# A change to a kernel

A Trainium2 kernel in Tile for eight cores. Each change is traced through the code before it is run; then its result is given, and at the end why.

## The inputs

From the reference program:

~~~python
kernel_name = 'mk_conv_seq_d2_conv_nchw1024_d26d3c'
~~~

The reference program's inputs, by name, type and shape, before any split over the cores:

~~~text
x: bfloat16 [2, 1024, 64, 64]
L0_conv_w1: bfloat16 [256, 1024, 1, 1]
L0_conv_g1: bfloat16 [256]
L0_conv_b1: bfloat16 [256]
L0_conv_m1: bfloat16 [256]
L0_conv_v1: bfloat16 [256]
L0_conv_w_off: bfloat16 [18, 256, 3, 3]
L0_conv_b_off: bfloat16 [18]
L0_conv_w2: bfloat16 [256, 256, 3, 3]
L0_conv_g2: bfloat16 [256]
L0_conv_b2: bfloat16 [256]
L0_conv_m2: bfloat16 [256]
L0_conv_v2: bfloat16 [256]
L0_conv_w3: bfloat16 [1024, 256, 1, 1]
L0_conv_g3: bfloat16 [1024]
L0_conv_b3: bfloat16 [1024]
L0_conv_m3: bfloat16 [1024]
L0_conv_v3: bfloat16 [1024]
L1_conv_Wt: bfloat16 [512, 1024]
L1_conv_Wp: bfloat16 [512, 1024]
L1_conv_Wg: bfloat16 [512, 1024]
L1_conv_Wz: bfloat16 [1024, 512]
L1_conv_gn_w: bfloat16 [1024]
L1_conv_gn_b: bfloat16 [1024]
~~~

## The kernel

This version passes the check below.

~~~python
import math
import concourse.bass as bass
import concourse.tile as tile
from concourse import mybir
from concourse.libnrt import PhysicalAddress, get_dma_mask_from_physical, logical_to_physical_core_id
from concourse.masks import make_identity
BF = mybir.dt.bfloat16
F32 = mybir.dt.float32
I32 = mybir.dt.int32
U32 = mybir.dt.uint32
ALU = mybir.AluOpType
AF = mybir.ActivationFunctionType
GROUPS = [list(range(8))]
P = 128
NB = 2
GAMMA = 1e-4
NPIECE = 4
def input_shard_spec():
    return {}
def kernel(tc, ins, outs):
    nc = tc.nc
    out = outs[0]
    x = ins["x"].rearrange("b c h w -> b c (h w)")
    pid = nc.partition_id()
    beta = math.exp(-2.0 * GAMMA)
    a2 = [(2.0 * GAMMA) ** o / math.factorial(o) * beta for o in range(3)]
    NTOT = 1024.0 * 4096.0
    T = [nc.dram_tensor(f"T{b}", [4096, 512], BF) for b in range(NB)]
    OG = [nc.dram_tensor("OG0", [8 * P, 4096], BF), nc.dram_tensor("OG1", [1024, 4096], BF)]
    with (
        nc.allow_non_contiguous_dma(reason="halo rows and small vectors"),
        tc.sbuf_pool(name="const", bufs=1) as cp,
        tc.sbuf_pool(name="act", bufs=2) as ap_,
        tc.sbuf_pool(name="one", bufs=1) as op_,
        tc.sbuf_pool(name="g", bufs=8) as gp,
        tc.sbuf_pool(name="small", bufs=2) as sp,
        tc.psum_pool(name="ps", bufs=3) as pp,
        tc.psum_pool(name="pst", bufs=1) as ptp,
        tc.psum_pool(name="psd", bufs=2) as pdp,
        tc.psum_pool(name="psc", bufs=1) as pcp,
    ):
        xt = [ap_.tile([P, 8, 640], BF, name=f"xt{b}", tag="xt") for b in range(NB)]
        par = cp.tile([64, P], BF, name="par")
        PCOL = {}
        row = 0
        order = ("g1", "b1", "m1", "v1", "g2", "b2", "m2", "v2", "g3", "b3", "m3", "v3", "gn_w", "gn_b")
        for nme in order:
            full = ("L1_conv_" if nme.startswith("gn") else "L0_conv_") + nme
            n = ins[full].shape[0] // P
            PCOL[nme] = (row, n, full)
            row += n
        assert row == 64
        def load_par(names, eng):
            for nme in names:
                r, n, full = PCOL[nme]
                eng.dma_start(out=par[r:r + n, :], in_=ins[full].rearrange("(n p) -> n p", p=P))
        load_par(order[:4], nc.scalar)
        w1n = [op_.tile([P, 1024], BF, name=f"w1n{o}") for o in range(2)]
        for o in range(2):
            nc.sync.dma_start(out=w1n[o][:], in_=ins["L0_conv_w1"].rearrange("o c a b -> o (c a b)")[o * P:(o + 1) * P, :])
        def load_x(b, n):
            xs = x[b].rearrange("(t p) s -> p t s", p=P)
            for i in range(n):
                t = slice(i * 8 // n, (i + 1) * 8 // n)
                nc.sync.dma_start(out=xt[b][:, t, 64:576], in_=xs[:, t, bass.ds(pid * 512, 512)])
            nc.sync.dma_start(out=xt[b][:, :, 0:64], in_=xs[:, :, bass.ds(((pid * 8 + 63) % 64) * 64, 64)])
            nc.sync.dma_start(out=xt[b][:, :, 576:640], in_=xs[:, :, bass.ds(((pid * 8 + 8) % 64) * 64, 64)])
        load_x(0, 2)
        load_par(order[4:], nc.gpsimd)
        boff = cp.tile([P, 18], BF, name="boff")
        nc.scalar.dma_start(out=boff[:], in_=ins["L0_conv_b_off"][:].partition_broadcast(P))
        woffn = cp.tile([18, 2304], BF, name="woffn")
        nc.scalar.dma_start(out=woffn[:], in_=ins["L0_conv_w_off"].rearrange("o c a b -> o (c a b)"))
        load_x(1, 1)
        shard = op_.tile([P, 3, 4, P], BF, name="shard")
        for i, nme in enumerate(("Wp", "Wg", "Wt")):
            nc.sync.dma_start(out=shard[:, i], in_=ins["L1_conv_" + nme].rearrange("(m p) c -> p m c", p=P)[:, :, bass.ds(pid * P, P)])
        shz = op_.tile([P, 512], BF, name="shz")
        nc.sync.dma_start(out=shz[:], in_=ins["L1_conv_Wz"][bass.ds(pid * P, P), :])
        sh3 = op_.tile([P, 256], BF, name="sh3")
        nc.sync.dma_start(out=sh3[:], in_=ins["L0_conv_w3"].rearrange("o c a b -> o (c a b)")[bass.ds(pid * P, P), :])
        w2n = [op_.tile([P, 2304], BF, name=f"w2n{o}") for o in range(2)]
        for o in range(2):
            nc.sync.dma_start(out=w2n[o][:], in_=ins["L0_conv_w2"].rearrange("o c a b -> o (c a b)")[o * P:(o + 1) * P, :])
        ident = cp.tile([P, P], BF, name="ident")
        make_identity(nc, ident[:])
        onesb = cp.tile([P, 1], BF, name="onesb")
        nc.vector.memset(onesb[:], 1.0)
        ones = cp.tile([P, P], F32, name="ones")
        nc.vector.memset(ones[:], 1.0)
        tab = cp.tile([P, 24], F32, name="tab")
        nc.vector.memset(tab[:, 0:16], 1.0)
        nc.vector.memset(tab[:, 0:1], 0.0)
        nc.vector.memset(tab[:, 15:16], 0.0)
        for i in range(8):
            nc.vector.memset(tab[:, 16 + i:17 + i], float(8 * i))
        mine = cp.tile([P, 3], F32, name="mine")
        for i in range(3):
            nc.vector.tensor_copy(mine[:, i:i + 1], tab[:, bass.ds(pid + 8 * i, 1)])
        pi = cp.tile([P, 1], I32, name="pi")
        nc.gpsimd.iota(pi[:], [[0, 1]], base=0, channel_multiplier=1)
        pq = cp.tile([P, 2], I32, name="pq")
        nc.vector.tensor_scalar(pq[:, 0:1], pi[:], 4, None, op0=ALU.arith_shift_right)
        nc.vector.tensor_scalar(pq[:, 1:2], pi[:], 15, None, op0=ALU.bitwise_and)
        yb = cp.tile([P, 1], F32, name="yb")
        xb = cp.tile([P, 1], F32, name="xb")
        nc.vector.tensor_copy(yb[:], pq[:, 0:1])
        nc.vector.tensor_add(yb[:], yb[:], mine[:, 2:3])
        nc.vector.tensor_copy(xb[:], pq[:, 1:2])
        base = cp.tile([P, 4, 9, 2], F32, name="base")
        for j in range(4):
            nc.vector.tensor_copy(base[:, j].rearrange("p k c -> p (k c)"), boff[:])
            for k in range(9):
                nc.vector.tensor_scalar(base[:, j, k, 0:1], base[:, j, k, 0:1], yb[:, 0:1], float(k // 3 - 1), op0=ALU.add, op1=ALU.add)
            xj = sp.tile([P, 1], F32, name="xj")
            nc.vector.tensor_scalar(xj[:], xb[:], 4.0, float(j), op0=ALU.mult, op1=ALU.add)
            for k in range(9):
                nc.vector.tensor_scalar(base[:, j, k, 1:2], base[:, j, k, 1:2], xj[:, 0:1], float(k % 3 - 1), op0=ALU.add, op1=ALU.add)
        flip = [0]
        def evac(dst, src, eng=None):
            if eng is None:
                flip[0] ^= 1
                eng = "v" if flip[0] else "s"
            if eng == "v":
                nc.vector.tensor_copy(dst, src)
            else:
                nc.scalar.copy(dst, src)
        parT = cp.tile([P, 64], F32, name="parT")
        def pc(nme):
            r, n, _ = PCOL[nme]
            return parT[:, r:r + n]
        sc, bi = {}, {}
        def par_cols(lo, hi, stages):
            pt_ = ptp.tile([P, 8, P], BF, name="tp", tag="tp")
            nc.tensor.transpose(pt_[:, 0, :hi], par[0:hi, :], ident[0:hi, 0:hi])
            nc.vector.tensor_copy(parT[:, lo:hi], pt_[:, 0, lo:hi])
            for s, n in stages:
                t_ = cp.tile([P, n], F32, name="sc" + s)
                b_ = cp.tile([P, n], F32, name="bi" + s)
                nc.vector.tensor_scalar(t_[:], pc("v" + s), 1e-5, None, op0=ALU.add)
                nc.scalar.sqrt(t_[:], t_[:])
                nc.vector.reciprocal(t_[:], t_[:])
                nc.vector.tensor_mul(t_[:], t_[:], pc("g" + s))
                nc.vector.tensor_mul(b_[:], pc("m" + s), t_[:])
                nc.vector.tensor_sub(b_[:], pc("b" + s), b_[:])
                sc[s], bi[s] = t_, b_
        par_cols(0, 8, (("1", 2),))
        def transposes(dst, srcs, eng=None):
            pt = ptp.tile([P, 8, P], BF, name="tp", tag="tp")
            m = srcs[0].shape[0]
            for i, s in enumerate(srcs):
                nc.tensor.transpose(pt[:, i, :m], s, ident[:m, :m])
            evac(dst, pt[:, :len(srcs), :m], eng)
        w1T = cp.tile([P, 8, 256], BF, name="w1T")
        for o in range(2):
            transposes(w1T[:, :, o * P:(o + 1) * P], [w1n[o][:, k * P:(k + 1) * P] for k in range(8)])
        X = [op_.tile([P, 3, 2, 10, 64], BF, name=f"X{b}", tag=f"X{b}") for b in range(NB)]
        S = [op_.tile([P, 4, 2, 256], BF, name=f"S{b}") for b in range(NB)]
        woffT = cp.tile([P, 2, 9, 18], BF, name="woffT")
        WC = [op_.tile([P, 4, 9, 4], F32, name=f"WC{b}") for b in range(NB)]
        IDX = [op_.tile([P, 4, 9], I32, name=f"IDX{b}") for b in range(NB)]
        w2T = cp.tile([P, 2, 9, 256], BF, name="w2T")
        WS = op_.tile([P, 2304], BF, name="WS")
        WB = op_.tile([P, 8, 2304], BF, name="WB")
        rs = cp.tile([P, 8], F32, name="rs")
        h2 = [op_.tile([P, 2, 512], BF, name=f"h2_{b}") for b in range(NB)]
        x1 = [op_.tile([P, 8, 512], BF, name=f"x1_{b}") for b in range(NB)]
        tsb = [op_.tile([P, 4, 512], BF, name=f"t{b}") for b in range(NB)]
        AR = {}
        for key in ("a0", "z0", "a1", "z1"):
            AR[key] = (cp.tile([P, 4], F32, name="ars" + key), cp.tile([2, 8, 4], F32, name="ard" + key))
        shared = [T[0][:, :], T[1][:, :], WB[:], OG[0][:, :], OG[1][:, :]] + [AR[k][1][:] for k in AR]
        with tc.collective(replica_groups=GROUPS, shared_outs=shared, sems=8 + NPIECE) as cc:
            SEM = dict(zip(["T0", "T1", "W", "a0", "z0", "a1", "z1", "o0"] + [f"o1_{i}" for i in range(NPIECE)], cc.sems))
            def conv1(b):
                nc.vector.memset(X[b][:, 0, :, :, 0:1], 0.0)
                nc.vector.memset(X[b][:, 2, :, :, 63:64], 0.0)
                pss = {}
                for i, (h, o) in enumerate(((0, 0), (0, 1), (1, 0), (1, 1))):
                    pss[h, o] = pp.tile([P, 512], F32, name="ps", tag="ps") if i < 3 or b else pdp.tile([P, 512], F32, name="pd1", tag="pd")
                for k in range(8):
                    for h, o in pss:
                        nc.tensor.matmul(pss[h, o][:, :320], w1T[:, k, o * P:(o + 1) * P], xt[b][:, k, h * 320:(h + 1) * 320], start=(k == 0), stop=(k == 7))
                for h, o in pss:
                    dst, src = X[b][:, 1, o, 5 * h:5 * h + 5, :], pss[h, o][:, :320].rearrange("p (r w) -> p r w", w=64)
                    if o or b:
                        nc.scalar.activation(dst, src, AF.Relu, bias=bi["1"][:, o:o + 1], scale=sc["1"][:, o:o + 1])
                    else:
                        nc.vector.tensor_scalar(dst, src, sc["1"][:, o:o + 1], bi["1"][:, o:o + 1], op0=ALU.mult, op1=ALU.add)
                        nc.vector.tensor_scalar(dst, dst, 0.0, None, op0=ALU.max)
                nc.vector.tensor_scalar(X[b][:, 1, :, 0, :], X[b][:, 1, :, 0, :], mine[:, 0:1], None, op0=ALU.mult)
                nc.vector.tensor_scalar(X[b][:, 1, :, 9, :], X[b][:, 1, :, 9, :], mine[:, 1:2], None, op0=ALU.mult)
            def shifts(b):
                for o in range(2):
                    nc.vector.tensor_copy(X[b][:, 0, o, :, 1:64], X[b][:, 1, o, :, 0:63])
                    nc.vector.tensor_copy(X[b][:, 2, o, :, 0:63], X[b][:, 1, o, :, 1:64])
            def px(b, o, dy, dx, j):
                return X[b][:, 1 + dx, o, 1 + dy:9 + dy, :].rearrange("p r (q j) -> p j (r q)", j=4)[:, j]
            def tsource(b):
                for jj in range(2):
                    pt = ptp.tile([P, 8, P], BF, name="tp", tag="tp")
                    for j in range(2):
                        for dy in range(2):
                            for o in range(2):
                                nc.tensor.transpose(pt[:, j * 4 + dy * 2 + o, :], px(b, o, dy, 0, 2 * jj + j), ident[:])
                    evac(S[b][:, 2 * jj:2 * jj + 2].rearrange("p j d c -> p (j d c)"), pt[:].rearrange("p a c -> p (a c)"))
            Tv = [T[b][:, :].rearrange("(R q j) f -> R q (j f)", j=4, R=8) for b in range(NB)]
            def send_T(b, lo, hi):
                return cc.remote_dma_broadcast_einops(Tv[b][:, lo:hi, :], S[b][lo:hi].rearrange("p j d c -> p (j d c)"), remote_sem=SEM[f"T{b}"], repeat="R p f -> S R p f")
            def send_W(lo, hi):
                return cc.remote_dma_broadcast_einops(WB[lo:hi], WS[lo:hi], remote_sem=SEM["W"], repeat="R p f -> S p R f")
            def offsets(b):
                po = pp.tile([P, 512], F32, name="ps", tag="ps")
                for j in range(4):
                    i = 0
                    for k in range(9):
                        for o in range(2):
                            nc.tensor.matmul(po[:, j * 18:(j + 1) * 18], px(b, o, k // 3 - 1, k % 3 - 1, j), woffT[:, o, k, :], start=(i == 0), stop=(i == 17))
                            i += 1
                v = nc.vector
                Pt = sp.tile([P, 72], F32, name="Pt")
                v.tensor_add(Pt[:], po[:, :72], base[:].rearrange("p j k c -> p (j k c)"))
                Q = sp.tile([P, 72], F32, name="Q")
                v.tensor_scalar(Q[:], Pt[:], 0.0, 63.0, op0=ALU.max, op1=ALU.min)
                Qi = sp.tile([P, 72], I32, name="Qi")
                v.tensor_copy(Qi[:], Q[:])
                F = sp.tile([P, 72], F32, name="F")
                v.tensor_copy(F[:], Qi[:])
                C = sp.tile([P, 72], F32, name="C")
                v.tensor_tensor(C[:], F[:], Q[:], op=ALU.is_gt)
                v.tensor_sub(F[:], F[:], C[:])
                v.tensor_scalar(F[:], F[:], 62.0, None, op0=ALU.min)
                D = sp.tile([P, 72], F32, name="Dl")
                v.tensor_sub(D[:], Pt[:], F[:])
                W2 = sp.tile([P, 2, 72], F32, name="W2")
                for i in range(2):
                    v.tensor_scalar(C[:], D[:], -1.0, 1.0 + i, op0=ALU.mult, op1=ALU.add)
                    v.scalar_tensor_tensor(W2[:, i], D[:], 1.0 - i, C[:], op0=ALU.add, op1=ALU.min)
                    v.tensor_scalar(W2[:, i], W2[:, i], 0.0, None, op0=ALU.max)
                Wv = W2[:].rearrange("p i (n c) -> p i n c", c=2)
                WCv = WC[b][:].rearrange("p j k q -> p (j k) q")
                for dx in range(2):
                    for dy in range(2):
                        v.tensor_mul(WCv[:, :, dx * 2 + dy], Wv[:, dy, :, 0], Wv[:, dx, :, 1])
                Fv = F[:].rearrange("p (n c) -> p n c", c=2)
                FI = sp.tile([P, 36], F32, name="FI")
                v.scalar_tensor_tensor(FI[:], Fv[:, :, 0], 64.0, Fv[:, :, 1], op0=ALU.mult, op1=ALU.add)
                v.tensor_copy(IDX[b][:].rearrange("p j k -> p (j k)"), FI[:])
            def prep_shard():
                for i in range(3):
                    transposes(WS[:, i * 512:(i + 1) * 512].rearrange("p (m q) -> p m q", q=P), [shard[:, i, m] for m in range(4)])
                transposes(WS[:, 1536:2048].rearrange("p (m q) -> p m q", q=P), [shz[:, k * P:(k + 1) * P] for k in range(4)])
                transposes(WS[:, 2048:2304].rearrange("p (m q) -> p m q", q=P), [sh3[:, k * P:(k + 1) * P] for k in range(2)])
            def prep_w2(o):
                wv = w2n[o][:].rearrange("q (c k) -> q k c", k=9)
                for c in range(2):
                    transposes(w2T[:, c, 0:8, o * P:(o + 1) * P], [wv[:, k, c * P:(c + 1) * P] for k in range(8)])
                    transposes(w2T[:, c, 8:9, o * P:(o + 1) * P], [wv[:, 8, c * P:(c + 1) * P]])
            def small_allreduce(part, n, key):
                p1 = pp.tile([P, 512], F32, name="ps", tag="ps")
                nc.tensor.matmul(p1[:, :n], ones[:], part, start=True, stop=True)
                src, dst = AR[key]
                nc.vector.memset(src[:], 0.0)
                nc.vector.tensor_copy(src[:, :n], p1[:, :n])
                inc = cc.remote_dma_broadcast_einops(dst[:], src[0:2], remote_sem=SEM[key], repeat="R p f -> S p R f")
                cc.wait_inc(SEM[key], inc, acquire=[dst[:]])
                p2 = pp.tile([P, 512], F32, name="ps", tag="ps")
                nc.tensor.matmul(p2[:, :32], ones[0:1, :], dst[0:1].rearrange("p r f -> p (r f)"), start=True, stop=True)
                res = sp.tile([P, 4], F32, name="arr" + key)
                nc.vector.reduce_sum(res[:], p2[:, :32].rearrange("p (r f) -> p f r", f=4), axis=mybir.AxisListType.X)
                return res
            def deform(b):
                Tg = T[b][:, :]
                pcv = [pcp.tile([P, 512], F32, name=f"pc{o}") for o in range(2)]
                for k in range(9):
                    pd = [pdp.tile([P, 512], F32, name=f"pd{c}", tag="pd") for c in range(2)]
                    for j in range(4):
                        G = gp.tile([P, 1024], BF, name="G")
                        nc.gpsimd.indirect_dma_start(out=G[:], out_offset=None, in_=Tg, in_offset=bass.IndirectOffsetOnAxis(ap=IDX[b][:, j, k:k + 1].bitcast(U32), axis=0))
                        D = gp.tile([P, 4, P], BF, name="D", bufs=4)
                        for q in range(4):
                            nc.vector.tensor_scalar(D[:, q, :], ident[:], WC[b][:, j, k, q:q + 1], None, op0=ALU.mult)
                        for c in range(2):
                            for q in range(4):
                                nc.tensor.matmul(pd[c][:, j * P:(j + 1) * P], G[:, q * 256 + c * P:q * 256 + (c + 1) * P], D[:, q, :], start=(q == 0), stop=(q == 3))
                    for c in range(2):
                        sm = gp.tile([P, 512], BF, name="sm", bufs=4)
                        evac(sm[:].rearrange("p (q j) -> p j q", j=4), pd[c][:].rearrange("p (j q) -> p j q", j=4), "s")
                        for o in range(2):
                            nc.tensor.matmul(pcv[o][:], w2T[:, c, k, o * P:(o + 1) * P], sm[:], start=(k == 0 and c == 0), stop=(k == 8 and c == 1))
                    yield
                for o in range(2):
                    nc.scalar.activation(h2[b][:, o, :], pcv[o][:], AF.Relu, bias=bi["2"][:, o:o + 1], scale=sc["2"][:, o:o + 1])
            def conv3(b, m):
                ps = pp.tile([P, 512], F32, name="ps", tag="ps")
                for c in range(2):
                    nc.tensor.matmul(ps[:], WB[:, m, 2048 + c * P:2048 + (c + 1) * P], h2[b][:, c, :], start=(c == 0), stop=(c == 1))
                tm = sp.tile([P, 512], F32, name="tm")
                nc.vector.scalar_tensor_tensor(tm[:], ps[:], sc["3"][:, m:m + 1], xt[b][:, m, 64:576], op0=ALU.mult, op1=ALU.add)
                nc.scalar.activation(x1[b][:, m, :], tm[:], AF.Relu, bias=bi["3"][:, m:m + 1])
            def proj(b, w, m):
                ps = pp.tile([P, 512], F32, name="ps", tag="ps")
                for k in range(8):
                    nc.tensor.matmul(ps[:], WB[:, k, w * 512 + m * P:w * 512 + (m + 1) * P], x1[b][:, k, :], start=(k == 0), stop=(k == 7))
                return ps
            acc, cof, SB = {}, {}, {}
            ysb, zsb = {}, {}
            def attm(b, m):
                if m == 0:
                    acc[b] = sp.tile([P, 3, 4], F32, name="acc")
                g_ps = proj(b, 1, m)
                g = sp.tile([P, 512], F32, name="gs")
                nc.scalar.activation(g[:], g_ps[:], AF.Copy, accum_out=acc[b][:, 0, m:m + 1])
                p_ps = proj(b, 0, m)
                pg = sp.tile([P, 512], F32, name="pg")
                nc.vector.scalar_tensor_tensor(pg[:], p_ps[:], 1.0, g[:], op0=ALU.mult, op1=ALU.mult, accum_out=acc[b][:, 1, m:m + 1])
                nc.vector.scalar_tensor_tensor(g[:], p_ps[:], 1.0, pg[:], op0=ALU.mult, op1=ALU.mult, accum_out=acc[b][:, 2, m:m + 1])
            def attsum(b):
                part = sp.tile([P, 3], F32, name="part")
                nc.vector.reduce_sum(part[:], acc[b][:], axis=mybir.AxisListType.X)
                c = small_allreduce(part[:], 3, f"a{b}")
                for i in range(3):
                    nc.vector.tensor_scalar(c[:, i:i + 1], c[:, i:i + 1], a2[i], None, op0=ALU.mult)
                cof[b] = c
            def tproj(b, m):
                ps = proj(b, 2, m)
                nc.scalar.copy(tsb[b][:, m, :], ps[:])
            def ystage(b):
                c = cof[b]
                ysb[b] = op_.tile([P, 4, 512], BF, name=f"y{b}", tag=f"X{b}")
                zsb[b] = ap_.tile([P, 8, 512], BF, name=f"z{b}", tag="xt")
                for m in range(4):
                    u = sp.tile([P, 512], F32, name="u")
                    nc.vector.tensor_scalar(u[:], tsb[b][:, m, :], c[:, 2:3], c[:, 1:2], op0=ALU.mult, op1=ALU.add)
                    nc.vector.tensor_mul(ysb[b][:, m, :], u[:], tsb[b][:, m, :])
            stt, mvt = {}, {}
            def zm(b, m):
                if m == 0:
                    stt[b] = sp.tile([P, 8, 6], F32, name="st")
                    mvt[b] = sp.tile([P, 8, 2], F32, name="mv")
                ps = pp.tile([P, 512], F32, name="ps", tag="ps")
                for k in range(4):
                    nc.tensor.matmul(ps[:], WB[:, m, 1536 + k * P:1536 + (k + 1) * P], ysb[b][:, k, :], start=(k == 0), stop=(k == 3))
                nc.scalar.copy(zsb[b][:, m, :], ps[:])
                nc.vector.bn_stats(stt[b][:, m, :], ps[:])
                nc.vector.bn_aggr(mvt[b][:, m, :], stt[b][:, m, :])
            def zstats(b):
                mv, c = mvt[b], cof[b]
                v = nc.vector
                zb = sp.tile([P, 8], F32, name="zb")
                v.tensor_scalar(zb[:], rs[:], c[:, 0:1], None, op0=ALU.mult)
                mb = sp.tile([P, 8], F32, name="mb")
                v.tensor_add(mb[:], mv[:, :, 0], zb[:])
                sq = sp.tile([P, 8], F32, name="sq")
                v.tensor_mul(sq[:], mb[:], mb[:])
                v.tensor_add(sq[:], sq[:], mv[:, :, 1])
                part = sp.tile([P, 2], F32, name="part2")
                v.reduce_sum(part[:, 0:1], mb[:], axis=mybir.AxisListType.X)
                v.reduce_sum(part[:, 1:2], sq[:], axis=mybir.AxisListType.X)
                r = small_allreduce(part[:], 2, f"z{b}")
                v.tensor_scalar(r[:, 0:2], r[:, 0:2], 512.0 / NTOT, None, op0=ALU.mult)
                var = sp.tile([P, 1], F32, name="var")
                v.tensor_mul(var[:], r[:, 0:1], r[:, 0:1])
                v.tensor_sub(var[:], r[:, 1:2], var[:])
                v.tensor_scalar(var[:], var[:], 0.0, 1e-5, op0=ALU.max, op1=ALU.add)
                nc.scalar.sqrt(var[:], var[:])
                v.reciprocal(var[:], var[:])
                s = sp.tile([P, 8], F32, name="s")
                v.tensor_scalar(s[:], pc("gn_w"), var[:, 0:1], None, op0=ALU.mult)
                B = sp.tile([P, 8], F32, name="B")
                v.tensor_scalar(B[:], zb[:], r[:, 0:1], None, op0=ALU.subtract)
                v.tensor_mul(B[:], B[:], s[:])
                v.tensor_add(B[:], B[:], pc("gn_b"))
                SB[b] = (s, B)
            def final(b, m):
                s, B = SB[b]
                zz = sp.tile([P, 512], BF, name="zz")
                nc.scalar.activation(zz[:], zsb[b][:, m, :], AF.Identity, bias=B[:, m:m + 1], scale=s[:, m:m + 1])
                nc.vector.tensor_add(zsb[b][:, m, :], zz[:], x1[b][:, m, :])
            conv1(0)
            tsource(0)
            tinc = send_T(0, 0, P)
            cc.wait_inc(SEM["T0"], tinc, acquire=[T[0][:, :]])
            shifts(0)
            for o in range(2):
                wv = woffn[:].rearrange("q (c k) -> q k c", k=9)
                transposes(woffT[:, o, 0:8, :], [wv[:, k, o * P:(o + 1) * P] for k in range(8)])
                transposes(woffT[:, o, 8:9, :], [wv[:, 8, o * P:(o + 1) * P]])
            offsets(0)
            par_cols(8, 64, (("2", 2), ("3", 8)))
            prep_w2(0)
            prep_w2(1)
            def side0():
                conv1(1)
                tsource(1)
                shifts(1)
                yield
                offsets(1)
                yield
                inc = 0
                for i in range(0, 8, 2):
                    inc += send_T(1, i * 16, i * 16 + 16)
                    inc += send_T(1, i * 16 + 16, i * 16 + 32)
                    yield
                cc.wait_inc(SEM["T1"], inc, acquire=[T[1][:, :]])
                prep_shard()
                inc = 0
                for i in range(8):
                    inc += send_W(i * 16, i * 16 + 16)
                    if i % 3 == 2:
                        yield
                cc.wait_inc(SEM["W"], inc, acquire=[WB[:]])
                prs = pp.tile([P, 512], F32, name="ps", tag="ps")
                for m in range(8):
                    for k in range(4):
                        nc.tensor.matmul(prs[:, m:m + 1], WB[:, m, 1536 + k * P:1536 + (k + 1) * P], onesb[:], start=(k == 0), stop=(k == 3))
                nc.vector.tensor_copy(rs[:], prs[:, 0:8])
                yield
            def post(b):
                for m in range(8):
                    conv3(b, m)
                    if m % 4 == 3:
                        yield
                for m in range(4):
                    attm(b, m)
                    yield
                attsum(b)
                for m in range(4):
                    tproj(b, m)
                    if m % 2:
                        yield
                ystage(b)
                for m in range(8):
                    zm(b, m)
                    if m % 4 == 3:
                        yield
                zstats(b)
                yield
            def weave(main, side):
                for _ in main:
                    next(side, None)
                for _ in side:
                    pass
            weave(deform(0), side0())
            weave(deform(1), post(0))
            for m in range(8):
                final(0, m)
            inc = cc.remote_dma_broadcast_einops(OG[0][:, :], zsb[0][:].rearrange("p m f -> p (m f)"), remote_sem=SEM["o0"], repeat="R p f -> S (R p) f")
            cc.wait_inc(SEM["o0"], inc, acquire=[OG[0][:, :]])
            ov = out[0].rearrange("(m p) h w -> p m (h w)", p=P)
            for r in range(8):
                nc.sync.dma_start(out=ov[:, :, r * 512:(r + 1) * 512], in_=OG[0][r * P:(r + 1) * P, :].rearrange("p (m f) -> p m f", m=8))
            for _ in post(1):
                pass
            for m in range(8):
                final(1, m)
            MP = 8 // NPIECE
            OGv = OG[1].rearrange("(m p) s -> p m s", p=P)
            for arm in tc.SwitchCoreId([mybir.EngineType.Pool], n=512):
                rank = arm.logical % 8
                pas = logical_to_physical_core_id(arm.logical, arm.node_id_4, trn_type="TRN2")
                pad = logical_to_physical_core_id(arm.logical - rank, arm.node_id_4, trn_type="TRN2")
                dst = PhysicalAddress.from_phys(pad)
                mask = get_dma_mask_from_physical(pas, pad)
                free = [e for e in range(16) if mask >> e & 1][:8]
                for i in range(NPIECE):
                    cc.remote_dma(OGv[:, i * MP:(i + 1) * MP, rank * 512:(rank + 1) * 512], zsb[1][:, i * MP:(i + 1) * MP, :], remote_sem=SEM[f"o1_{i}"], pid=dst.pnc, routing_id=arm.pa.rid, dma_engine_mask=sum(1 << e for e in free))
                if rank == 0:
                    for i in range(NPIECE):
                        cc.wait_inc(SEM[f"o1_{i}"], 64, acquire=[OGv[:, i * MP:(i + 1) * MP, :]])
            o1 = out[1].rearrange("(m p) h w -> p m (h w)", p=P)
            with tc.If(pid == 0):
                for i in range(NPIECE):
                    nc.sync.dma_start(out=o1[:, i * MP:(i + 1) * MP, :], in_=OGv[:, i * MP:(i + 1) * MP, :])
~~~

## The check

Each version is built for the chip and then run in the instruction-level simulator with its race detector on. The run must end, and the outputs must be finite and agree with the reference within bounds. A version can fail by a data race, a semaphore race, a deadlock, NaN or inf, wrong values, a read of memory that it has not written, or a refusal by the build. The simulator fills memory that was never written with NaN and refuses most reads of bytes that still belong to an earlier tile. Tile gives a tile its slot at its first write; tiles of one tag take their slots in the order in which the code first writes them, while other ready work may be reordered; a deadlock over slots is found when the kernel is built.

## Change 1, to the kernel above

~~~diff
--- before.py
+++ after.py
@@ -26,7 +26,7 @@
     a2 = [(2.0 * GAMMA) ** o / math.factorial(o) * beta for o in range(3)]
     NTOT = 1024.0 * 4096.0
     T = [nc.dram_tensor(f"T{b}", [4096, 512], BF) for b in range(NB)]
-    OG = [nc.dram_tensor("OG0", [8 * P, 4096], BF), nc.dram_tensor("OG1", [1024, 4096], BF)]
+    OG = [nc.dram_tensor(f"OG{b}", [1024, 4096], BF) for b in range(NB)]
     with (
         nc.allow_non_contiguous_dma(reason="halo rows and small vectors"),
         tc.sbuf_pool(name="const", bufs=1) as cp,
@@ -39,6 +39,12 @@
         tc.psum_pool(name="psd", bufs=2) as pdp,
         tc.psum_pool(name="psc", bufs=1) as pcp,
     ):
+        ident = cp.tile([P, P], BF, name="ident")
+        make_identity(nc, ident[:])
+        onesb = cp.tile([P, 1], BF, name="onesb")
+        nc.vector.memset(onesb[:], 1.0)
+        ones = cp.tile([P, P], F32, name="ones")
+        nc.vector.memset(ones[:], 1.0)
         xt = [ap_.tile([P, 8, 640], BF, name=f"xt{b}", tag="xt") for b in range(NB)]
         par = cp.tile([64, P], BF, name="par")
         PCOL = {}
@@ -82,12 +88,6 @@
         w2n = [op_.tile([P, 2304], BF, name=f"w2n{o}") for o in range(2)]
         for o in range(2):
             nc.sync.dma_start(out=w2n[o][:], in_=ins["L0_conv_w2"].rearrange("o c a b -> o (c a b)")[o * P:(o + 1) * P, :])
-        ident = cp.tile([P, P], BF, name="ident")
-        make_identity(nc, ident[:])
-        onesb = cp.tile([P, 1], BF, name="onesb")
-        nc.vector.memset(onesb[:], 1.0)
-        ones = cp.tile([P, P], F32, name="ones")
-        nc.vector.memset(ones[:], 1.0)
         tab = cp.tile([P, 24], F32, name="tab")
         nc.vector.memset(tab[:, 0:16], 1.0)
         nc.vector.memset(tab[:, 0:1], 0.0)
@@ -97,25 +97,27 @@
         mine = cp.tile([P, 3], F32, name="mine")
         for i in range(3):
             nc.vector.tensor_copy(mine[:, i:i + 1], tab[:, bass.ds(pid + 8 * i, 1)])
-        pi = cp.tile([P, 1], I32, name="pi")
-        nc.gpsimd.iota(pi[:], [[0, 1]], base=0, channel_multiplier=1)
-        pq = cp.tile([P, 2], I32, name="pq")
-        nc.vector.tensor_scalar(pq[:, 0:1], pi[:], 4, None, op0=ALU.arith_shift_right)
-        nc.vector.tensor_scalar(pq[:, 1:2], pi[:], 15, None, op0=ALU.bitwise_and)
-        yb = cp.tile([P, 1], F32, name="yb")
-        xb = cp.tile([P, 1], F32, name="xb")
-        nc.vector.tensor_copy(yb[:], pq[:, 0:1])
-        nc.vector.tensor_add(yb[:], yb[:], mine[:, 2:3])
-        nc.vector.tensor_copy(xb[:], pq[:, 1:2])
-        base = cp.tile([P, 4, 9, 2], F32, name="base")
-        for j in range(4):
-            nc.vector.tensor_copy(base[:, j].rearrange("p k c -> p (k c)"), boff[:])
-            for k in range(9):
-                nc.vector.tensor_scalar(base[:, j, k, 0:1], base[:, j, k, 0:1], yb[:, 0:1], float(k // 3 - 1), op0=ALU.add, op1=ALU.add)
-            xj = sp.tile([P, 1], F32, name="xj")
-            nc.vector.tensor_scalar(xj[:], xb[:], 4.0, float(j), op0=ALU.mult, op1=ALU.add)
-            for k in range(9):
-                nc.vector.tensor_scalar(base[:, j, k, 1:2], base[:, j, k, 1:2], xj[:, 0:1], float(k % 3 - 1), op0=ALU.add, op1=ALU.add)
+        def offset_base():
+            pi = cp.tile([P, 1], I32, name="pi")
+            nc.gpsimd.iota(pi[:], [[0, 1]], base=0, channel_multiplier=1)
+            pq = cp.tile([P, 2], I32, name="pq")
+            nc.vector.tensor_scalar(pq[:, 0:1], pi[:], 4, None, op0=ALU.arith_shift_right)
+            nc.vector.tensor_scalar(pq[:, 1:2], pi[:], 15, None, op0=ALU.bitwise_and)
+            yb = cp.tile([P, 1], F32, name="yb")
+            xb = cp.tile([P, 1], F32, name="xb")
+            nc.vector.tensor_copy(yb[:], pq[:, 0:1])
+            nc.vector.tensor_add(yb[:], yb[:], mine[:, 2:3])
+            nc.vector.tensor_copy(xb[:], pq[:, 1:2])
+            base = cp.tile([P, 4, 9, 2], F32, name="base")
+            for j in range(4):
+                nc.vector.tensor_copy(base[:, j].rearrange("p k c -> p (k c)"), boff[:])
+                for k in range(9):
+                    nc.vector.tensor_scalar(base[:, j, k, 0:1], base[:, j, k, 0:1], yb[:, 0:1], float(k // 3 - 1), op0=ALU.add, op1=ALU.add)
+                xj = sp.tile([P, 1], F32, name="xj")
+                nc.vector.tensor_scalar(xj[:], xb[:], 4.0, float(j), op0=ALU.mult, op1=ALU.add)
+                for k in range(9):
+                    nc.vector.tensor_scalar(base[:, j, k, 1:2], base[:, j, k, 1:2], xj[:, 0:1], float(k % 3 - 1), op0=ALU.add, op1=ALU.add)
+            return base
         flip = [0]
         def evac(dst, src, eng=None):
             if eng is None:
@@ -160,8 +162,11 @@
         WC = [op_.tile([P, 4, 9, 4], F32, name=f"WC{b}") for b in range(NB)]
         IDX = [op_.tile([P, 4, 9], I32, name=f"IDX{b}") for b in range(NB)]
         w2T = cp.tile([P, 2, 9, 256], BF, name="w2T")
-        WS = op_.tile([P, 2304], BF, name="WS")
-        WB = op_.tile([P, 8, 2304], BF, name="WB")
+        WS = {}
+        WB = {}
+        for g_, w_ in (("A", 1280), ("B", 1024)):
+            WS[g_] = op_.tile([P, w_], BF, name="WS" + g_)
+            WB[g_] = op_.tile([P, 8, w_], BF, name="WB" + g_)
         rs = cp.tile([P, 8], F32, name="rs")
         h2 = [op_.tile([P, 2, 512], BF, name=f"h2_{b}") for b in range(NB)]
         x1 = [op_.tile([P, 8, 512], BF, name=f"x1_{b}") for b in range(NB)]
@@ -169,9 +174,9 @@
         AR = {}
         for key in ("a0", "z0", "a1", "z1"):
             AR[key] = (cp.tile([P, 4], F32, name="ars" + key), cp.tile([2, 8, 4], F32, name="ard" + key))
-        shared = [T[0][:, :], T[1][:, :], WB[:], OG[0][:, :], OG[1][:, :]] + [AR[k][1][:] for k in AR]
-        with tc.collective(replica_groups=GROUPS, shared_outs=shared, sems=8 + NPIECE) as cc:
-            SEM = dict(zip(["T0", "T1", "W", "a0", "z0", "a1", "z1", "o0"] + [f"o1_{i}" for i in range(NPIECE)], cc.sems))
+        shared = [T[0][:, :], T[1][:, :], WB["A"][:], WB["B"][:], OG[0][:, :], OG[1][:, :]] + [AR[k][1][:] for k in AR]
+        with tc.collective(replica_groups=GROUPS, shared_outs=shared, sems=8 + 2 * NPIECE) as cc:
+            SEM = dict(zip(["T0", "T1", "WA", "WB", "a0", "z0", "a1", "z1"] + [f"o{b}_{i}" for b in range(NB) for i in range(NPIECE)], cc.sems))
             def conv1(b):
                 nc.vector.memset(X[b][:, 0, :, :, 0:1], 0.0)
                 nc.vector.memset(X[b][:, 2, :, :, 63:64], 0.0)
@@ -207,8 +212,8 @@
             Tv = [T[b][:, :].rearrange("(R q j) f -> R q (j f)", j=4, R=8) for b in range(NB)]
             def send_T(b, lo, hi):
                 return cc.remote_dma_broadcast_einops(Tv[b][:, lo:hi, :], S[b][lo:hi].rearrange("p j d c -> p (j d c)"), remote_sem=SEM[f"T{b}"], repeat="R p f -> S R p f")
-            def send_W(lo, hi):
-                return cc.remote_dma_broadcast_einops(WB[lo:hi], WS[lo:hi], remote_sem=SEM["W"], repeat="R p f -> S p R f")
+            def send_W(g_, lo, hi):
+                return cc.remote_dma_broadcast_einops(WB[g_][lo:hi], WS[g_][lo:hi], remote_sem=SEM["W" + g_], repeat="R p f -> S p R f")
             def offsets(b):
                 po = pp.tile([P, 512], F32, name="ps", tag="ps")
                 for j in range(4):
@@ -247,16 +252,17 @@
                 v.scalar_tensor_tensor(FI[:], Fv[:, :, 0], 64.0, Fv[:, :, 1], op0=ALU.mult, op1=ALU.add)
                 v.tensor_copy(IDX[b][:].rearrange("p j k -> p (j k)"), FI[:])
             def prep_shard():
-                for i in range(3):
-                    transposes(WS[:, i * 512:(i + 1) * 512].rearrange("p (m q) -> p m q", q=P), [shard[:, i, m] for m in range(4)])
-                transposes(WS[:, 1536:2048].rearrange("p (m q) -> p m q", q=P), [shz[:, k * P:(k + 1) * P] for k in range(4)])
-                transposes(WS[:, 2048:2304].rearrange("p (m q) -> p m q", q=P), [sh3[:, k * P:(k + 1) * P] for k in range(2)])
+                transposes(WS["A"][:, 0:256].rearrange("p (m q) -> p m q", q=P), [sh3[:, k * P:(k + 1) * P] for k in range(2)])
+                for i in range(2):
+                    transposes(WS["A"][:, 256 + i * 512:768 + i * 512].rearrange("p (m q) -> p m q", q=P), [shard[:, i, m] for m in range(4)])
+                transposes(WS["B"][:, 0:512].rearrange("p (m q) -> p m q", q=P), [shard[:, 2, m] for m in range(4)])
+                transposes(WS["B"][:, 512:1024].rearrange("p (m q) -> p m q", q=P), [shz[:, k * P:(k + 1) * P] for k in range(4)])
             def prep_w2(o):
                 wv = w2n[o][:].rearrange("q (c k) -> q k c", k=9)
                 for c in range(2):
                     transposes(w2T[:, c, 0:8, o * P:(o + 1) * P], [wv[:, k, c * P:(c + 1) * P] for k in range(8)])
                     transposes(w2T[:, c, 8:9, o * P:(o + 1) * P], [wv[:, 8, c * P:(c + 1) * P]])
-            def small_allreduce(part, n, key):
+            def small_send(part, n, key):
                 p1 = pp.tile([P, 512], F32, name="ps", tag="ps")
                 nc.tensor.matmul(p1[:, :n], ones[:], part, start=True, stop=True)
                 src, dst = AR[key]
@@ -264,6 +270,8 @@
                 nc.vector.tensor_copy(src[:, :n], p1[:, :n])
                 inc = cc.remote_dma_broadcast_einops(dst[:], src[0:2], remote_sem=SEM[key], repeat="R p f -> S p R f")
                 cc.wait_inc(SEM[key], inc, acquire=[dst[:]])
+            def small_total(key):
+                dst = AR[key][1]
                 p2 = pp.tile([P, 512], F32, name="ps", tag="ps")
                 nc.tensor.matmul(p2[:, :32], ones[0:1, :], dst[0:1].rearrange("p r f -> p (r f)"), start=True, stop=True)
                 res = sp.tile([P, 4], F32, name="arr" + key)
@@ -294,36 +302,38 @@
             def conv3(b, m):
                 ps = pp.tile([P, 512], F32, name="ps", tag="ps")
                 for c in range(2):
-                    nc.tensor.matmul(ps[:], WB[:, m, 2048 + c * P:2048 + (c + 1) * P], h2[b][:, c, :], start=(c == 0), stop=(c == 1))
+                    nc.tensor.matmul(ps[:], WB["A"][:, m, c * P:(c + 1) * P], h2[b][:, c, :], start=(c == 0), stop=(c == 1))
                 tm = sp.tile([P, 512], F32, name="tm")
                 nc.vector.scalar_tensor_tensor(tm[:], ps[:], sc["3"][:, m:m + 1], xt[b][:, m, 64:576], op0=ALU.mult, op1=ALU.add)
                 nc.scalar.activation(x1[b][:, m, :], tm[:], AF.Relu, bias=bi["3"][:, m:m + 1])
             def proj(b, w, m):
                 ps = pp.tile([P, 512], F32, name="ps", tag="ps")
                 for k in range(8):
-                    nc.tensor.matmul(ps[:], WB[:, k, w * 512 + m * P:w * 512 + (m + 1) * P], x1[b][:, k, :], start=(k == 0), stop=(k == 7))
+                    nc.tensor.matmul(ps[:], WB[w[0]][:, k, w[1] + m * P:w[1] + (m + 1) * P], x1[b][:, k, :], start=(k == 0), stop=(k == 7))
                 return ps
             acc, cof, SB = {}, {}, {}
             ysb, zsb = {}, {}
             def attm(b, m):
                 if m == 0:
                     acc[b] = sp.tile([P, 3, 4], F32, name="acc")
-                g_ps = proj(b, 1, m)
+                g_ps = proj(b, ("A", 768), m)
                 g = sp.tile([P, 512], F32, name="gs")
                 nc.scalar.activation(g[:], g_ps[:], AF.Copy, accum_out=acc[b][:, 0, m:m + 1])
-                p_ps = proj(b, 0, m)
+                p_ps = proj(b, ("A", 256), m)
                 pg = sp.tile([P, 512], F32, name="pg")
                 nc.vector.scalar_tensor_tensor(pg[:], p_ps[:], 1.0, g[:], op0=ALU.mult, op1=ALU.mult, accum_out=acc[b][:, 1, m:m + 1])
                 nc.vector.scalar_tensor_tensor(g[:], p_ps[:], 1.0, pg[:], op0=ALU.mult, op1=ALU.mult, accum_out=acc[b][:, 2, m:m + 1])
             def attsum(b):
                 part = sp.tile([P, 3], F32, name="part")
                 nc.vector.reduce_sum(part[:], acc[b][:], axis=mybir.AxisListType.X)
-                c = small_allreduce(part[:], 3, f"a{b}")
+                small_send(part[:], 3, f"a{b}")
+            def attfin(b):
+                c = small_total(f"a{b}")
                 for i in range(3):
                     nc.vector.tensor_scalar(c[:, i:i + 1], c[:, i:i + 1], a2[i], None, op0=ALU.mult)
                 cof[b] = c
             def tproj(b, m):
-                ps = proj(b, 2, m)
+                ps = proj(b, ("B", 0), m)
                 nc.scalar.copy(tsb[b][:, m, :], ps[:])
             def ystage(b):
                 c = cof[b]
@@ -333,6 +343,12 @@
                     u = sp.tile([P, 512], F32, name="u")
                     nc.vector.tensor_scalar(u[:], tsb[b][:, m, :], c[:, 2:3], c[:, 1:2], op0=ALU.mult, op1=ALU.add)
                     nc.vector.tensor_mul(ysb[b][:, m, :], u[:], tsb[b][:, m, :])
+            def row_sums():
+                prs = pp.tile([P, 512], F32, name="ps", tag="ps")
+                for m in range(8):
+                    for k in range(4):
+                        nc.tensor.matmul(prs[:, m:m + 1], WB["B"][:, m, 512 + k * P:512 + (k + 1) * P], onesb[:], start=(k == 0), stop=(k == 3))
+                nc.vector.tensor_copy(rs[:], prs[:, 0:8])
             stt, mvt = {}, {}
             def zm(b, m):
                 if m == 0:
@@ -340,15 +356,17 @@
                     mvt[b] = sp.tile([P, 8, 2], F32, name="mv")
                 ps = pp.tile([P, 512], F32, name="ps", tag="ps")
                 for k in range(4):
-                    nc.tensor.matmul(ps[:], WB[:, m, 1536 + k * P:1536 + (k + 1) * P], ysb[b][:, k, :], start=(k == 0), stop=(k == 3))
+                    nc.tensor.matmul(ps[:], WB["B"][:, m, 512 + k * P:512 + (k + 1) * P], ysb[b][:, k, :], start=(k == 0), stop=(k == 3))
                 nc.scalar.copy(zsb[b][:, m, :], ps[:])
                 nc.vector.bn_stats(stt[b][:, m, :], ps[:])
                 nc.vector.bn_aggr(mvt[b][:, m, :], stt[b][:, m, :])
-            def zstats(b):
+            zbt = {}
+            def zsend(b):
                 mv, c = mvt[b], cof[b]
                 v = nc.vector
                 zb = sp.tile([P, 8], F32, name="zb")
                 v.tensor_scalar(zb[:], rs[:], c[:, 0:1], None, op0=ALU.mult)
+                zbt[b] = zb
                 mb = sp.tile([P, 8], F32, name="mb")
                 v.tensor_add(mb[:], mv[:, :, 0], zb[:])
                 sq = sp.tile([P, 8], F32, name="sq")
@@ -357,7 +375,11 @@
                 part = sp.tile([P, 2], F32, name="part2")
                 v.reduce_sum(part[:, 0:1], mb[:], axis=mybir.AxisListType.X)
                 v.reduce_sum(part[:, 1:2], sq[:], axis=mybir.AxisListType.X)
-                r = small_allreduce(part[:], 2, f"z{b}")
+                small_send(part[:], 2, f"z{b}")
+            def zfin(b):
+                zb = zbt[b]
+                v = nc.vector
+                r = small_total(f"z{b}")
                 v.tensor_scalar(r[:, 0:2], r[:, 0:2], 512.0 / NTOT, None, op0=ALU.mult)
                 var = sp.tile([P, 1], F32, name="var")
                 v.tensor_mul(var[:], r[:, 0:1], r[:, 0:1])
@@ -377,6 +399,25 @@
                 zz = sp.tile([P, 512], BF, name="zz")
                 nc.scalar.activation(zz[:], zsb[b][:, m, :], AF.Identity, bias=B[:, m:m + 1], scale=s[:, m:m + 1])
                 nc.vector.tensor_add(zsb[b][:, m, :], zz[:], x1[b][:, m, :])
+            def to_rank0(b):
+                MP = 8 // NPIECE
+                OGv = OG[b].rearrange("(m p) s -> p m s", p=P)
+                for arm in tc.SwitchCoreId([mybir.EngineType.Pool], n=512):
+                    rank = arm.logical % 8
+                    pas = logical_to_physical_core_id(arm.logical, arm.node_id_4, trn_type="TRN2")
+                    pad = logical_to_physical_core_id(arm.logical - rank, arm.node_id_4, trn_type="TRN2")
+                    dst = PhysicalAddress.from_phys(pad)
+                    mask = get_dma_mask_from_physical(pas, pad)
+                    free = [e for e in range(16) if mask >> e & 1][:8]
+                    for i in range(NPIECE):
+                        cc.remote_dma(OGv[:, i * MP:(i + 1) * MP, rank * 512:(rank + 1) * 512], zsb[b][:, i * MP:(i + 1) * MP, :], remote_sem=SEM[f"o{b}_{i}"], pid=dst.pnc, routing_id=arm.pa.rid, dma_engine_mask=sum(1 << e for e in free))
+                    if rank == 0:
+                        for i in range(NPIECE):
+                            cc.wait_inc(SEM[f"o{b}_{i}"], 64, acquire=[OGv[:, i * MP:(i + 1) * MP, :]])
+                ob = out[b].rearrange("(m p) h w -> p m (h w)", p=P)
+                with tc.If(pid == 0):
+                    for m in range(8):
+                        nc.sync.dma_start(out=ob[:, m, :], in_=OGv[:, m, :])
             conv1(0)
             tsource(0)
             tinc = send_T(0, 0, P)
@@ -386,36 +427,23 @@
                 wv = woffn[:].rearrange("q (c k) -> q k c", k=9)
                 transposes(woffT[:, o, 0:8, :], [wv[:, k, o * P:(o + 1) * P] for k in range(8)])
                 transposes(woffT[:, o, 8:9, :], [wv[:, 8, o * P:(o + 1) * P]])
+            base = offset_base()
             offsets(0)
             par_cols(8, 64, (("2", 2), ("3", 8)))
             prep_w2(0)
             prep_w2(1)
-            def side0():
-                conv1(1)
-                tsource(1)
-                shifts(1)
-                yield
-                offsets(1)
-                yield
-                inc = 0
-                for i in range(0, 8, 2):
-                    inc += send_T(1, i * 16, i * 16 + 16)
-                    inc += send_T(1, i * 16 + 16, i * 16 + 32)
-                    yield
-                cc.wait_inc(SEM["T1"], inc, acquire=[T[1][:, :]])
-                prep_shard()
+            conv1(1)
+            prep_shard()
+            tsource(1)
+            shifts(1)
+            offsets(1)
+            def pieces(g_, per):
                 inc = 0
                 for i in range(8):
-                    inc += send_W(i * 16, i * 16 + 16)
-                    if i % 3 == 2:
+                    inc += send_W(g_, i * 16, i * 16 + 16)
+                    if i % per == per - 1:
                         yield
-                cc.wait_inc(SEM["W"], inc, acquire=[WB[:]])
-                prs = pp.tile([P, 512], F32, name="ps", tag="ps")
-                for m in range(8):
-                    for k in range(4):
-                        nc.tensor.matmul(prs[:, m:m + 1], WB[:, m, 1536 + k * P:1536 + (k + 1) * P], onesb[:], start=(k == 0), stop=(k == 3))
-                nc.vector.tensor_copy(rs[:], prs[:, 0:8])
-                yield
+                cc.wait_inc(SEM["W" + g_], inc, acquire=[WB[g_][:]])
             def post(b):
                 for m in range(8):
                     conv3(b, m)
@@ -429,46 +457,38 @@
                     tproj(b, m)
                     if m % 2:
                         yield
+                attfin(b)
+                if b == 0:
+                    row_sums()
                 ystage(b)
                 for m in range(8):
                     zm(b, m)
                     if m % 4 == 3:
                         yield
-                zstats(b)
-                yield
-            def weave(main, side):
+                zsend(b)
+            def weave(main, *sides):
                 for _ in main:
-                    next(side, None)
-                for _ in side:
-                    pass
-            weave(deform(0), side0())
-            weave(deform(1), post(0))
+                    for sd in sides:
+                        next(sd, None)
+                for sd in sides:
+                    for _ in sd:
+                        pass
+            weave(deform(0), pieces("A", 1))
+            tinc = send_T(1, 0, P)
+            cc.wait_inc(SEM["T1"], tinc, acquire=[T[1][:, :]])
+            weave(deform(1), pieces("B", 2), post(0))
+            p1 = post(1)
+            next(p1)
+            next(p1)
+            zfin(0)
             for m in range(8):
                 final(0, m)
-            inc = cc.remote_dma_broadcast_einops(OG[0][:, :], zsb[0][:].rearrange("p m f -> p (m f)"), remote_sem=SEM["o0"], repeat="R p f -> S (R p) f")
-            cc.wait_inc(SEM["o0"], inc, acquire=[OG[0][:, :]])
-            ov = out[0].rearrange("(m p) h w -> p m (h w)", p=P)
-            for r in range(8):
-                nc.sync.dma_start(out=ov[:, :, r * 512:(r + 1) * 512], in_=OG[0][r * P:(r + 1) * P, :].rearrange("p (m f) -> p m f", m=8))
-            for _ in post(1):
+            next(p1)
+            next(p1)
+            to_rank0(0)
+            for _ in p1:
                 pass
+            zfin(1)
             for m in range(8):
                 final(1, m)
-            MP = 8 // NPIECE
-            OGv = OG[1].rearrange("(m p) s -> p m s", p=P)
-            for arm in tc.SwitchCoreId([mybir.EngineType.Pool], n=512):
-                rank = arm.logical % 8
-                pas = logical_to_physical_core_id(arm.logical, arm.node_id_4, trn_type="TRN2")
-                pad = logical_to_physical_core_id(arm.logical - rank, arm.node_id_4, trn_type="TRN2")
-                dst = PhysicalAddress.from_phys(pad)
-                mask = get_dma_mask_from_physical(pas, pad)
-                free = [e for e in range(16) if mask >> e & 1][:8]
-                for i in range(NPIECE):
-                    cc.remote_dma(OGv[:, i * MP:(i + 1) * MP, rank * 512:(rank + 1) * 512], zsb[1][:, i * MP:(i + 1) * MP, :], remote_sem=SEM[f"o1_{i}"], pid=dst.pnc, routing_id=arm.pa.rid, dma_engine_mask=sum(1 << e for e in free))
-                if rank == 0:
-                    for i in range(NPIECE):
-                        cc.wait_inc(SEM[f"o1_{i}"], 64, acquire=[OGv[:, i * MP:(i + 1) * MP, :]])
-            o1 = out[1].rearrange("(m p) h w -> p m (h w)", p=P)
-            with tc.If(pid == 0):
-                for i in range(NPIECE):
-                    nc.sync.dma_start(out=o1[:, i * MP:(i + 1) * MP, :], in_=OGv[:, i * MP:(i + 1) * MP, :])
+            to_rank0(1)
~~~

### Trace

1. The hunks, in order.
- OG[0] becomes [1024, 4096], the same shape as before.
- `ident`, `onesb` and `ones` are built first.
- The base table moves into `offset_base()`.
- WS/WB split into A (1280 columns) and B (1024 columns).
- `shared` has one more entry; `sems` goes from 12 to 16.
- `send_W` and `prep_shard` take the group.
- The allreduce splits into `small_send` and `small_total`.
- `conv3`, `proj`, `attm`, `tproj` and `zm` get new columns.
- `attsum`/`attfin`, `row_sums` and `zsend`/`zfin` are split out.
- `to_rank0(b)` serves both images.
- `conv1(1)`, `prep_shard`, `tsource(1)`, `shifts(1)` and `offsets(1)` run before `deform(0)`.
- T1 goes out in one send after `deform(0)`.
- `weave` takes several sides, and `post(1)` is interleaved with image 0's tail.

2. Names. Does `offsets` find `base`? It is a free name, bound by `base = offset_base()` before `offsets(0)`. Inside that function, `boff` has been loaded and `mine` filled. `ident` is written before the first `par_cols`. `p1 = post(1)` and the `p1` inside `small_send` are separate scopes. `zbt[b]` is set in `zsend` before `zfin` reads it.

3. Columns. Group A is sh3 in 0:256, then i=0 (Wp) in 256:768 and i=1 (Wg) in 768:1280. Group B is shard 2 (Wt) in 0:512 and Wz in 512:1024. `conv3` reads A at c*P, at most 256. `attm` takes g from ("A", 768), which is Wg, and p from ("A", 256), which is Wp; the old indices were 1 and 0, so they agree. For m=3 the Wg slice is 768+384:1280, inside the width. `tproj` reads B at 0; `zm` and `row_sums` read B at 512 and end at 1024. Every column is written by `prep_shard`. The bytes are 2560+2048 = 4608, as in the old 2304 columns, and WB likewise, so space does not grow.

4. Semaphores. The name list has T0, T1, WA, WB, a0, z0, a1, z1, which is 8, plus o0_0..o0_3 and o1_0..o1_3, which is 8. That makes 16 = 8 + 2*4, so `zip` drops none. Each name is waited on once. WA collects eight sends and then one wait for the sum; WB does the same, so the two groups cannot satisfy each other's waits.

5. PSUM. Pools hold 3 + 1 + 2 + 2 = 8 banks. `conv1(1)` asks for four "ps" tiles from three slots, since `i < 3 or b` is true for every i. Does that lock? At k=0 the fourth tile has no slot. The matmuls k=1..7 of the first three tiles do not depend on it and are ready work, so they may go ahead. The first tile is then evacuated and frees a slot for the fourth, whose eight matmuls read `w1T` and `xt[1]`, both still present. Its earlier place in the program does not alter this, since the "ps" tiles before it (`offsets(0)`) have readers that precede it. There is no cycle.

6. Image 1 preparation. `tsource(1)` reads X[1] variant 1 after `conv1(1)`; `shifts(1)` precedes `offsets(1)`, which reads variants 0 and 2 with edge columns from the memsets. `S[1]` is complete before `send_T(1, 0, P)`, and the T1 wait precedes the gathers of `deform(1)`. Could cores block each other here? Every core issues its send before its wait, and the send needs nothing from a peer beyond WA, which each core also sent first. This closes.

7. First weave. `deform(0)` yields nine times. `pieces("A", 1)` sends i=0..7 at trips 1 to 8, and trip 9 executes the WA wait. The tail of `deform(0)` writes `h2[0]`. Then come T1's send and wait.

8. Second weave. With `per` = 2, trip 1 sends i=0,1, trip 4 sends i=6,7, and trip 5 waits WB. `post(0)`: trips 1-2 are `conv3`; 3-6 are `attm` 0..3; trip 7 is `attsum` and `tproj` 0,1, the first read of WB["B"]; trip 8 is `tproj` 2,3; trip 9 is `attfin`, `row_sums`, `ystage`, `zm` 0..3. The wait at trip 5 precedes trip 7. `rs` is written at trip 9 and read in `zsend(0)` after `zm` 4..7. The WA wait came before this weave. `cof[0]` exists before `ystage(0)`.

9. Slots in "xt". The order is xt0, xt1, z0, z1, with two slots. z0 is first written in `zm(0,0)`; the readers of xt0, `conv1(0)` and `conv3(0,·)`, precede it. z1 is first written in `zm(1,0)`, after two `next(p1)` calls have traced all `conv3(1,·)`, the last readers of xt1. So z1 need not wait for z0. The riskier question is z0, which is still a DMA source in `to_rank0(0)` while `post(1)` continues. xt1's slot is free for z1, and nothing later writes z0 itself. y1 takes the slot of X1, whose last reader is `offsets(1)`.

10. Slots in "small", bufs=2. Across the interleave, `zb` of image 0 is read by `zfin(0)` before `zsend(1)` writes another. `s` and `B` of image 0 are used by `final(0, ·)` before `zfin(1)`. `acc[1]` is the second of its tag, and `acc[0]` was consumed in `attsum(0)`. The results are named "arra0", "arrz0" and so on, one per key. No tile needs a third slot while two live.

11. Split allreduce. `small_send` holds the wait with `acquire=[dst[:]]`, and `small_total(key)` reads the same `AR[key][1]` later. For z0 the wait is traced at the end of `post(0)`, and the read comes in `zfin(0)`. The source column count is 4, with the memset before the copy. The order is intact.

12. `to_rank0(0)`. Each rank sends four pieces of two m-blocks, [P, 2, 512], into columns rank*512..+512. Ranks 0 to 7 tile 4096 columns; pieces 0..3 tile m=0..7. On rank 0 the wait per semaphore is 64 = 8 senders × 8 engines, the count of the old o1 code, and each o0_i has only those increments. Nothing else touches OG[0]. The copy `ob[:, m, :]` from `OGv[:, m, :]` covers all eight m, each inside an acquired piece.

13. Does placing this block mid-kernel deadlock? Rank 0's Pool waits for all eight z0 transfers. Another core reaches its transfer after `zfin(0)`, which needs the z0 exchange; rank 0 sent its part before `to_rank0(0)`. The first exchange after the block is a1, inside `attsum(1)`, since four `next(p1)` calls stop at `attm(1, 1)`. No peer needs a1 before sending OG[0] data. Rank 0 sends a1 after its wait is met, so there is no loop.

14. out[0] used to be written by every core and is now written under `tc.If(pid == 0)`, as out[1] was. The passing version gave out[1] only on core 0, so that core's copy is what the comparison has to use. The inner code of `SwitchCoreId` is not printed, so its cost when used twice cannot be traced.

15. Evacuation engines shift with `flip`, since `prep_shard` moved before `tsource(1)`. Vector and scalar may both read PSUM and write BF in SBUF. All moved operands stay legal.

16. Weighing: no missing writer, no crossed semaphore and no wrong column was found. The riskiest new access is the mid-kernel remote read of `zsb[0]` with `post(1)` still to write z1. It is closed by the last `conv3(1, 7)` read of xt1 standing before `zm(1, 0)`. Some doubt remains over the second switch block sitting in mid-stream. The forecast is a pass.

Verdict before the run: it passes the check (chance of passing: 80 in 100).

### Result

The version passed the check.

## Why change 1 passed

A near version failed with a data race:

~~~text
concourse.bass_interp.WorkerRaceCondition: Worker process crashed during simulation: 1 (exit code 1), 2 (exit code 1), 3 (exit code 1), 4 (exit code 1), 5 (exit code 1), 6 (exit code 1), 7 (exit code 1), 8 (exit code 1)
Worker 1 raised bass_rust.RaceCondition: Multi-core race on WBB_243: prior op issued by core 0, current op issued by core 0 (detected on core 0)
READ(WBB_243) without proper synchronization with prior op WRITE(WBB_243) that updates collective_3_88 to 2, but this READ only waited on collective_3_88 >= 0.
[cut]
~~~

From that version to this one:

~~~diff
--- before.py
+++ after.py
@@ -438,9 +438,10 @@
             shifts(1)
             offsets(1)
-            def pieces(g_):
+            def pieces(g_, per):
                 inc = 0
                 for i in range(8):
                     inc += send_W(g_, i * 16, i * 16 + 16)
-                    yield
+                    if i % per == per - 1:
+                        yield
                 cc.wait_inc(SEM["W" + g_], inc, acquire=[WB[g_][:]])
             def post(b):
@@ -473,8 +474,8 @@
                     for _ in sd:
                         pass
-            weave(deform(0), pieces("A"))
+            weave(deform(0), pieces("A", 1))
             tinc = send_T(1, 0, P)
             cc.wait_inc(SEM["T1"], tinc, acquire=[T[1][:, :]])
-            weave(deform(1), pieces("B"), post(0))
+            weave(deform(1), pieces("B", 2), post(0))
             p1 = post(1)
             next(p1)
~~~

The weak place is the second weave, where group B's sends run beside their first readers. By default `cc.wait_inc` executes nothing. It declares a count, and this core's later reads and writes of the buffers in `acquire=` wait for it, so its position in the trace decides.

In `weave(deform(1), pieces("B", 2), post(0))` the line `if i % per == per - 1` makes `pieces` yield after i=1, 3, 5 and 7, on trips 1 to 4. Trip 5 reaches `cc.wait_inc(SEM["W" + g_], inc, acquire=[WB[g_][:]])`. `post(0)` spends trips 1 and 2 in `conv3` and 3 to 6 in `attm`, all on `WB["A"]`. The first read of `WB["B"]` is `tproj` on trip 7, after the declaration.

The near version yielded after every send, so the eight sends filled trips 1 to 8 and the declaration came on trip 9. `tproj` 0 to 3 were traced on trips 7 and 8 with no count to wait for. The message says so: a READ of `WBB_243` that "only waited on collective_3_88 >= 0" against a WRITE that raises it to 2. The reader is likely `proj` called by `tproj`. Group A is safe with per = 1, since its readers come only in the next weave.

The deciding rule is the settled fact about `cc.wait_inc`; the message agrees with it.

On a chip. No chip run of this version is shown, and a pass in the simulator leaves that open.

The trace in hindsight. The forecast was right. Step 8 decided it: declaration on trip 5, first `WB["B"]` read on trip 7, recounted and correct.

False words:
- Step 7, "trip 9 executes the WA wait": it is only declared there. The same holds for step 8, "trip 5 waits WB"; its trip number is right.
- Step 13, "Rank 0's Pool waits" and "Rank 0 sends a1 after its wait is met": by default the wait itself holds no engine, in rank 0's Switch arm too; the copies out of `OG[0]` wait.
- Step 6, "needs nothing from a peer beyond WA": `send_T(1, 0, P)` reads `S[1]` and needs no WA count.

Step 16 named the `zsb[0]` read as riskiest; the near version's race shows the WB declaration was a real risk.

Step 14 rested on an inference about which core's output is compared, which the pass bears out for the checker. Its other doubt, the cost of using the switch twice, is not settled by a pass; only that the second use builds and runs correctly is.

To carry over. When sends, their `cc.wait_inc` and the readers are spread over interleaved generators, count the trips: the declaration must be traced before the first read of the acquired buffer, because an earlier read waits for nothing.
